# A change to a kernel

A Trainium2 kernel in raw Bass. Each change is traced through the code before it is run; then its result is given, and at the end why.

## The inputs

From the reference program:

~~~python
kernel_name = 'mk_vit_tower_postln_d2_tok_img768_r4_07f5bb'
~~~

The reference program's inputs, by name, type and shape:

~~~text
x: float32 [64, 3, 64, 64]
L0_tok_ln_gamma: float32 [3840]
L0_tok_ln_beta: float32 [3840]
L0_tok_w: float32 [3840, 192]
L0_tok_b: float32 [192]
L0_attn_w_qkv: float32 [576, 192]
L0_attn_w_proj: float32 [192, 192]
L0_attn_b_proj: float32 [192]
L0_ffn_ln1_g: float32 [192]
L0_ffn_ln1_b: float32 [192]
L0_ffn_qkv_w: float32 [192, 576]
L0_ffn_proj_w: float32 [192, 192]
L0_ffn_proj_b: float32 [192]
L0_ffn_ln2_g: float32 [192]
L0_ffn_ln2_b: float32 [192]
L0_ffn_gate_w: float32 [192, 8]
L0_ffn_gate_b: float32 [8]
L0_ffn_w1: float32 [8, 192, 768]
L0_ffn_b1: float32 [8, 768]
L0_ffn_w2: float32 [8, 768, 192]
L0_ffn_b2: float32 [8, 192]
L1_attn_W_in: float32 [192, 768]
L1_attn_conv_w: float32 [384, 1, 4]
L1_attn_conv_b: float32 [384]
L1_attn_W_x: float32 [384, 416]
L1_attn_W_dt: float32 [384, 384]
L1_attn_b_dt: float32 [384]
L1_attn_A_log: float32 [384, 16]
L1_attn_D: float32 [384]
L1_attn_W_out: float32 [384, 192]
L1_ffn_gate_weight: float32 [8, 192]
L1_ffn_gate_bias: float32 [8]
L1_ffn_w1: float32 [8, 128, 192]
L1_ffn_w2: float32 [8, 192, 128]
L1_ffn_w3: float32 [8, 128, 192]
L1_ffn_sw1: float32 [128, 192]
L1_ffn_sw2: float32 [192, 128]
L1_ffn_sw3: float32 [128, 192]
~~~

## The kernel

This version passes the check below. Parts that the changes do not touch are left out, as marked.

~~~python
import concourse.bass as bass
from concourse import mybir
from contextlib import ExitStack
F32 = mybir.dt.float32
BF16 = mybir.dt.bfloat16
ALU = mybir.AluOpType
ACT = mybir.ActivationFunctionType
AX = mybir.AxisListType
IMAGES, CHANNELS, SIDE, PATCH = 64, 3, 64, 16
SEQ = (SIDE // PATCH) ** 2
TOKENS = IMAGES * SEQ
DIM, HEADS = 192, 12
HD = DIM // HEADS
HALF = DIM // 2
HH = HEADS // 2
P = 128
BT = 256
U = BT // P
BLOCKS = TOKENS // BT
# ... lines 20 to 35 left out
C_NEG = C_MASK + 32
C_HEAD = C_NEG + 32
C_TRI = C_HEAD + HH
C_CNT = C_TRI + 64
C_END = C_CNT + PK
# ... lines 41 to 44 left out
        self.sem, self.per = sem, per
    def at(self, i, k):
        return i * self.per + k
# ... lines 48 to 62 left out
def tower(nc, d, out):
    ctx = ExitStack()
    with ctx:
# ... lines 66 to 69 left out
        def signal(name, per=1):
            return Signal(ctx.enter_context(nc.semaphore(name)), per)
        cst = sb("cst", [P, C_END])
        ident = cst[:, C_IDENT:C_IDENT + P]
        mask = cst[:, C_MASK:C_MASK + 32]
        neg = cst[:, C_NEG:C_NEG + 32]
        tri = cst[:, C_TRI:C_TRI + 64].rearrange("p (e f) -> p e f", e=8)
        cnt = cst[0:PR, C_CNT:C_CNT + PK]
# ... lines 78 to 80 left out
        ln12 = sb("ln12", [HALF, 8])
        tokgb = sb("tokgb", [PR, 2, SHIFTS, PK])
        qkv_w = [sb(f"qkv_w{n}", [HALF, 2, 3 * DIM]) for n in range(2)]
        proj_w = [sb(f"proj_w{n}", [HALF, 2, DIM]) for n in range(2)]
        gate0_w = sb("gate0_w", [HALF, 2, EXPERTS])
        w1 = [sb(f"w1_{n}", [HALF, 2, HIDDEN]) for n in range(2)]
# ... lines 87 to 89 left out
        in_w = sb("in_w", [HALF, 2, 2 * INNER])
# ... lines 91 to 94 left out
        gate1_w = sb("gate1_w", [HALF, 2, EXPERTS])
        f1_w = sb("f1_w", [HALF, 2, FFN * INTER])
        f3_w = sb("f3_w", [HALF, 2, FFN * INTER])
# ... lines 98 to 101 left out
        ones = sb("ones", [P, P])
# ... lines 103 to 105 left out
        pick = sb("pick", [HALF, 32], BF16)
        decay = sb("decay", [P, CH, STATE])
        xb = sb("xb", [PR, PK, BT])
        shared = sb("shared", [P, 2 * HH * BT])
        sq = shared[0:PR, 0:PK * BT].rearrange("p (k t) -> p k t", k=PK)
        kx = shared[0:HALF, :].rearrange("p (m h t) -> p m h t", m=2, h=HH)
# ... lines 112 to 120 left out
        hT = sb("hT", [HALF, 2, BT])
        qT = sb("qT", [HALF, 2, BT])
        kT = sb("kT", [HALF, 2, BT])
        vt = sb("vt", [P, U, DIM])
        l1 = sb("l1", [HALF, 2, 2 * BI])
# ... lines 126 to 129 left out
        oT = sb("oT", [HALF, 2, BT])
        h2T = sb("h2T", [HALF, 2, BT])
# ... lines 132 to 140 left out
        h3 = sb("h3", [P, U, DIM])
        h3T = sb("h3T", [HALF, 2, BT])
        h4T = sb("h4T", [HALF, 2, BT])
# ... lines 144 to 146 left out
        at = [0]
# ... lines 148 to 154 left out
        h4, rb = (part(U * DIM).rearrange("p (u e) -> p u e", u=U) for _ in range(2))
# ... lines 156 to 163 left out
        bcT = sb("bcT", [HALF, BT], BF16)
# ... lines 165 to 169 left out
        fin = sb("fin", [P, U, DIM])
# ... lines 171 to 185 left out
        R = [bank(f"ring{n}") for n in range(3)]
        loads = ["cst", "tok", "rows", "attn1", "attn2", "gate0", "scan", "ffn"]
# ... lines 188 to 193 left out
        tok_mm = signal("tok_mm", 2)
# ... lines 195 to 202 left out
        k_ready = signal("k_ready", 2)
        kx_ready, v_ready = signal("kx_ready", 2), signal("v_ready", 2)
# ... lines 205 to 216 left out
        h3_ready = signal("h3_ready")
# ... lines 218 to 221 left out
        dtp_mm, dtp_ready, dt_mm = signal("dtp_mm"), signal("dtp_ready"), signal("dt_mm")
        abs_done, exp_done, sp_ready = signal("abs_done"), signal("exp_done"), signal("sp_ready")
        t_bc, bcT_ready = signal("t_bc"), signal("bcT_ready")
        delta_ready, du_ready = signal("delta_ready"), signal("du_ready")
        STEPS = STATE // 2 * CH
        bcast_mm = signal("bcast_mm", STATE)
        dA_ready, dbu_ready, scan_ready, hc_ready, y_added = (signal(n, STEPS) for n in (
# ... lines 229 to 234 stand in the diff
        f13_mm, sg_ready, gg_ready, fy_mm, fy_taken = (signal(n, FFN) for n in (
            "f13_mm", "sg_ready", "gg_ready", "fy_mm", "fy_taken"))
        fin_ready, fin_free = signal("fin_ready"), signal("fin_free", 16)
        exp_a, neg_a, tokw_part = signal("exp_a"), signal("neg_a"), signal("tokw_part")
        dve_a, dve_m, dve_s, dve_b = (signal("dve_a", 29), signal("dve_m", 15), signal("dve_s", 19),
                                      signal("dve_b", 30))
        block = ctx.enter_context(nc.Block())
        @block.sync
        def _(sp):
            def load(name, *pairs):
                for dst, src in pairs:
                    sp.dma_start(dst, src).then_inc(ld[name].sem, 16)
            def load_x(i):
                sp.dma_start(xb[:, :, :].rearrange("p k t -> p (k t)"),
                             d["x"][bass.ds(i, 1), :, :].rearrange("a p n -> (a p) n")
                             ).then_inc(x_loaded.sem, 16)
            def load_experts(i):
                for e in range(EXPERTS + 1):
                    if e < EXPERTS:
                        if e >= 2:
                            sp.wait_ge(hid_mm.sem, hid_mm.at(i, (e - 1) * HM // 2))
                        elif not first(i):
                            sp.wait_ge(hid_mm.sem, hid_mm.at(i, 0))
                        sp.dma_start(w1[e % 2][:, :, :], d["w1"][e, :, :, :]).then_inc(w1_loaded[e % 2].sem, 16)
                    if e:
                        p = e - 1
                        if p >= 2:
                            sp.wait_ge(y_mm.sem, y_mm.at(i, p - 1))
                        elif not first(i):
                            sp.wait_ge(y_mm.sem, y_mm.at(i, 0))
                        sp.dma_start(w2[p % 2][:, :, :], d["w2"][p, :, :, :]).then_inc(w2_loaded[p % 2].sem, 16)
            sp.sem_inc(fin_free.sem, 16)
            load("cst", (cst[:, :], d["cst"]), (tokgb[:, :, :, :], d["tokgb"]))
            for s in range(SHIFTS):
                load("tok", (wraw[:, s, :, :], d["tok_w"][:, s, :, :]))
            load_x(0)
            load("rows", (rows[:, :], d["rows"].partition_broadcast(P)), (ln12[:, :], d["ln12"]),
                 (cols[:, :, :], d["cols"]), (b1[:, :], d["b1"]))
            load("attn1", (qkv_w[0][:, :, :], d["qkv1"]), (proj_w[0][:, :, :], d["proj1"]))
            load("attn2", (qkv_w[1][:, :, :], d["qkv2"]), (proj_w[1][:, :, :], d["proj2"]))
            load("gate0", (gate0_w[:, :, :], d["gate0"]), (b2[:, :], d["b2"]))
            load("scan", (in_w[:, :, :], d["in_w"]), (x_w[:, :, :], d["x_w"]),
                 (dt_w[:, :, :], d["dt_w"]), (out_w[:, :, :], d["out_w"]))
            load("ffn", (gate1_w[:, :, :], d["gate1"]), (f1_w[:, :, :], d["f1"]), (f3_w[:, :, :], d["f3"]),
                 (f2_w[:, :, :], d["f2"]))
            sp.wait_ge(tok_mm.sem, tok_mm.at(0, 2))
            load_x(1)
            load_experts(0)
            with sp.Fori(1, BLOCKS - 1) as i:
                sp.wait_ge(tok_mm.sem, tok_mm.at(i, 2))
                load_x(i + 1)
                load_experts(i)
            load_experts(BLOCKS - 1)
            sp.wait_ge(fin_free.sem, fin_free.at(BLOCKS, 16))
        @block.tensor
        def _(pe):
            def mm(o, l, r, first=True, last=True):
                return nc.tensor.matmul(o, l, r, start=first, stop=last)
            def turn(src, dst, sig):
                for h in range(2):
                    for u in range(U):
                        ins = nc.tensor.transpose(dst[0:HALF, h * BT + u * P:h * BT + (u + 1) * P],
                                                  src[:, u, h * HALF:(h + 1) * HALF], ident)
# ... lines 298 to 300 left out
            loaded("cst", 2)
            loaded("tok", SHIFTS)
            pe.wait_ge(ready.sem, 1)
            for s in range(SHIFTS):
                for k in range(PK):
                    ins = mm(X0[:, 0:DIM], tokgb[:, 1, s, k:k + 1].broadcast_to([PR, P]), wraw[:, s, k, :],
# ... lines 307 to 309 left out
            for k in range(PK):
                ins = mm(X1[:, 0:DIM], ones[0:PR, :], tokw[:, k, 0:DIM], k == 0, k == PK - 1)
            ins.then_inc(colsum_mm.sem, 1)
            for name, n in (("attn1", 2), ("attn2", 2)):
                loaded(name, n)
            def tok(a):
                pe.wait_ge(x_loaded.sem, x_loaded.at(a, 16))
                pe.wait_ge(ready.sem, 2)
                for u in range(U):
                    for k in range(PK):
# ... lines 320 to 325 stand in the diff
                        at = U * (DIM + 1) + u
                        ins = mm(X0[:, at:at + 1], sq[:, k, u * P:(u + 1) * P], cnt[:, k:k + 1],
                                 k == 0, k == PK - 1)
                ins.then_inc(tok_mm.sem, 1)
            def turn_input(n, a):
                pe.wait_ge(h_a.sem, h_a.at(a, n + 1))
                turn((h0, z)[n], X1, t_a)
            def queries_keys(n, a):
                pe.wait_ge(tc_a.sem, tc_a.at(a, 2 * n + 1))
                for part, bank_ in ((0, X0), (1, X1)):
                    for m in range(2):
                        at = part * DIM + m * HALF
                        for kk in range(2):
                            ins = mm(bank_[0:HALF, m * BT:(m + 1) * BT], qkv_w[n][:, kk, at:at + HALF],
# ... lines 340 to 348 left out
            def scores(n, a):
                pe.wait_ge(kx_ready.sem, kx_ready.at(a, n + 1))
                pe.wait_ge(v_ready.sem, v_ready.at(a, n + 1))
                for u, bank_ in ((0, X0), (1, X1)):
                    for g in range(4):
                        at = u * P + 32 * g
                        for m in range(2):
                            ins = mm(bank_[32 * g:32 * g + 32, m * HH * 32:(m + 1) * HH * 32],
                                     qT[:, m, at:at + 32], kx[:, m, :, at:at + 32])
# ... lines 358 to 413 left out
            def expert_out(e, m):
                pe.wait_ge(w2_loaded[e % 2].sem, w2_loaded[e % 2].at(m, 16 * (e // 2 + 1)))
                pe.wait_ge(hid_ready.sem, hid_ready.at(m, (e + 1) * HM // 2))
                if e == 0:
                    pe.wait_ge(acc0_ready.sem, acc0_ready.at(m, 1))
                else:
                    pe.wait_ge(y_taken.sem, y_taken.at(m, e))
                for u in range(U):
                    for k in range(HM):
                        ins = mm(Y[:, u * DIM:(u + 1) * DIM], he[e % 2][:, k, u * P:(u + 1) * P],
                                 w2[e % 2][:, k, :], k == 0, k == HM - 1)
                ins.then_inc(y_mm.sem, 1)
            def turn_h3(m):
                pe.wait_ge(h3_ready.sem, h3_ready.at(m, 1))
                turn(h3, X0, t_h3)
# ... lines 429 to 459 left out
            def turn_bc(m):
                pe.wait_ge(bc3_ready.sem, bc3_ready.at(m, 1))
                for u in range(U):
                    ins = nc.tensor.transpose(Yb[0:HALF, u * P:(u + 1) * P],
# ... lines 464 to 466 left out
            def spread(e, b):
# ... lines 468 to 470 left out
                for part in range(2):
# ... lines 472 to 475 left out
                    for k in range(2):
                        s = part * STATE + 2 * e + k
                        ins = mm(R[(2 * e + part) % 3][:, k * BT:(k + 1) * BT],
                                 pick[:, s:s + 1].broadcast_to([HALF, P]), bcT[:, :])
                    ins.then_inc(bcast_mm.sem, 1)
            def scan_out(b):
                pe.wait_ge(yz_ready.sem, yz_ready.at(b, 1))
                for u in range(U):
                    for c in range(CH):
                        ins = mm(R[1][:, u * DIM:(u + 1) * DIM], yy[:, c, u * P:(u + 1) * P], out_w[:, c, :],
                                 c == 0, c == CH - 1)
                ins.then_inc(out_mm.sem, 1)
            def turn_h4(b):
                pe.wait_ge(h4_ready.sem, h4_ready.at(b, 1))
                turn(h4, R[2], t_h4)
            def gate1(b):
                pe.wait_ge(h4T_ready.sem, h4T_ready.at(b, 1))
                for u in range(U):
                    for kk in range(2):
                        ins = mm(R[0][:, u * 8:u * 8 + 8], h4T[:, kk, u * P:(u + 1) * P], gate1_w[:, kk, :],
                                 kk == 0, kk == 1)
                ins.then_inc(gate1_mm.sem, 1)
            def ffn_in(e, b):
# ... lines 499 to 502 left out
                for at, w in ((0, f1_w), (BT, f3_w)):
                    for kk in range(2):
                        ins = mm(R[(e + 1) % 2][:, at:at + BT], w[:, kk, e * INTER:(e + 1) * INTER],
                                 h4T[:, kk, :], kk == 0, kk == 1)
                ins.then_inc(f13_mm.sem, 1)
            def ffn_out(e, b):
                pe.wait_ge(gg_ready.sem, gg_ready.at(b, e + 1))
                if e:
                    pe.wait_ge(fy_taken.sem, fy_taken.at(b, e))
                for u in range(U):
                    ins = mm(R[2][:, u * DIM:(u + 1) * DIM], gg[e % 2][:, u * P:(u + 1) * P], f2_w[:, e, :])
                ins.then_inc(fy_mm.sem, 1)
# ... lines 515 to 526 stand in the diff
                    turn_input(0, a)
                if b is not None:
                    spread(1, b)
                if m is not None:
                    gate_bias(m)
                    expert_out(0, m)
                if a is not None:
                    queries_keys(0, a)
# ... lines 535 to 540 left out
                if m is not None:
                    expert_out(1, m)
# ... lines 543 to 550 left out
                if m is not None:
                    expert_out(2, m)
# ... lines 553 to 560 left out
                if m is not None:
                    expert_out(3, m)
# ... lines 563 to 570 left out
                if m is not None:
                    expert_out(4, m)
# ... lines 573 to 580 left out
                if m is not None:
                    expert_out(5, m)
                if a is not None:
                    weigh_values(1, a)
                if m is not None:
                    hidden(7, m)
                if a is not None:
                    turn_heads(1, a)
                if b is not None:
                    spread(7, b)
                if m is not None:
# ... lines 592 to 606 stand in the diff
                if b is not None:
                    ffn_in(0, b)
                    ffn_in(1, b)
                    ffn_out(0, b)
                    ffn_in(2, b)
                    ffn_out(1, b)
                    ffn_in(3, b)
                    ffn_out(2, b)
# ... lines 615 to 636 left out
            with pe.Fori(1, BLOCKS - 1) as i:
                step(i + 1, i, i - 1)
            step(None, BLOCKS - 1, BLOCKS - 2)
            step(None, None, BLOCKS - 1)
        @block.scalar
        def _(act):
            act.wait_ge(ld["cst"].sem, 32)
            act.wait_ge(ld["rows"].sem, 64)
            def two(ap):
                return ap.rearrange("p (u e) -> p u e", u=U)
            def two96(bank_):
                return bank_[0:HALF, :].rearrange("p (h t) -> p h t", h=2)
# ... lines 649 to 654 left out
            def squares(a):
                act.wait_ge(x_loaded.sem, x_loaded.at(a, 16))
                act.activation(sq[:, :, :], xb[:, :, :], ACT.Square).then_inc(sq_ready.sem, 1)
# ... lines 658 to 666 left out
            def queries_keys(a):
                act.wait_ge(qk_mm.sem, qk_mm.at(a, 2))
                act.activation(qT[:, :, :], two96(X0), ACT.Copy).then_inc(q_ready.sem, 1)
                act.activation(kT[:, :, :], two96(X1), ACT.Copy).then_inc(k_ready.sem, 1)
            def values(n, a):
                act.wait_ge(v_mm.sem, v_mm.at(a, n + 1))
                act.activation(vt[:, :, :], two(X0[:, 0:U * DIM]), ACT.Copy).then_inc(v_ready.sem, 1)
            def heads_out(a):
                act.wait_ge(pv_mm.sem, pv_mm.at(a, 1))
                act.activation(ot[:, :, :], two(X0[:, 0:U * DIM]), ACT.Copy).then_inc(o_ready.sem, 1)
# ... lines 677 to 697 left out
            def turned_h3(m):
                act.wait_ge(t_h3.sem, t_h3.at(m, 1))
                act.activation(h3T[:, :, :], two96(X0), ACT.Copy).then_inc(h3T_ready.sem, 1)
# ... lines 701 to 737 left out
            def turned_bc(m):
                act.wait_ge(t_bc.sem, t_bc.at(m, 1))
                act.activation(bcT[:, :], Yb[0:HALF, 0:BT], ACT.Copy).then_inc(bcT_ready.sem, 1)
# ... lines 741 to 754 left out
            def turned_h4(b):
                act.wait_ge(t_h4.sem, t_h4.at(b, 1))
                act.activation(h4T[:, :, :], two96(R[2]), ACT.Copy).then_inc(h4T_ready.sem, 1)
            def gate1_tanh(b):
                act.wait_ge(gate1_mm.sem, gate1_mm.at(b, 1))
                act.activation(th[:, :, :], two(R[0][:, 0:16]), ACT.Tanh, scale=0.5).then_inc(th_ready.sem, 1)
            def ffn_silu(e, b):
                act.wait_ge(f13_mm.sem, f13_mm.at(b, e + 1))
# ... lines 763 to 781 stand in the diff
                if m is not None:
                    gelu(1, m)
                if a is not None:
                    turned_h0(a)
                if b is not None:
                    decays(1, b)
                if m is not None:
# ... lines 789 to 817 left out
                if a is not None:
                    softmax_exp(a)
                if b is not None:
                    decays(6, b)
                if m is not None:
                    gelu(7, m)
                if a is not None:
# ... lines 825 to 834 stand in the diff
                if b is not None:
                    ffn_silu(0, b)
                    ffn_silu(1, b)
                if m is not None:
                    u_silu(m)
                if b is not None:
                    ffn_silu(2, b)
# ... lines 842 to 847 left out
                if m is not None:
                    bc_exp(m)
                    softplus(m)
                if b is not None:
                    ffn_silu(6, b)
                if m is not None:
                    turned_bc(m)
# ... lines 855 to 861 stand in the diff
                step(i + 1, i, i - 1)
            step(None, BLOCKS - 1, BLOCKS - 2)
            step(None, None, BLOCKS - 1)
        @block.vector
        def _(dve):
            V = nc.vector
            ca, cm, cs, cb = (Chain(dve, s) for s in (dve_a, dve_m, dve_s, dve_b))
            V.memset(ones[:, :], 1.0)
# ... lines 870 to 873 left out
            dve.wait_ge(ld["cst"].sem, 32)
            V.tensor_copy(tokw[:, :, DIM:DIM + 1], cnt.unsqueeze(2))
# ... lines 876 to 879 left out
            dve.wait_ge(ld["tok"].sem, 16 * SHIFTS)
            for s in range(SHIFTS):
                for k in range(PK):
                    gain, w, o = tokgb[:, 0, s, k:k + 1], wraw[:, s, k, :], tokw[:, k, 0:DIM]
                    if s == 0:
                        ins = V.tensor_scalar(o, w, gain, None, ALU.mult)
                    else:
                        ins = V.scalar_tensor_tensor(out=o, in0=w, scalar=gain, in1=o, op0=ALU.mult, op1=ALU.add)
# ... lines 888 to 893 left out
            V.tensor_tensor(tok_bw[:, :], X0[:, 0:DIM], tok_b, ALU.add)
# ... lines 895 to 898 left out
            V.tensor_scalar(decay[:, :, :], decay[:, :, :], -1.0, None, ALU.mult).then_inc(neg_a.sem, 1)
            def norm(i, ch, src, dst, k, var, rs, bufs, done):
# ... lines 901 to 908 left out
                V.tensor_scalar(ve_[:, :], mv_[:, :, 1], EPS, None, ALU.add).then_inc(var.sem, 1)
                dve.wait_ge(rs.sem, rs.at(i, k))
                for u in range(U):
                    ins = V.tensor_scalar(dst[:, u, :], src[:, u, :], mv_[:, u, 0:1], rstd_[:, u:u + 1],
                                          ALU.subtract, ALU.mult)
# ... lines 914 to 918 left out
            def two(ap):
                return ap.rearrange("p (u e) -> p u e", u=U)
            def tok(a):
                ca.start(a)
                dve.wait_ge(tok_mm.sem, tok_mm.at(a, 2))
                sums = X0[:, DIM:2 * (DIM + 1):DIM + 1]
                ca.link(V.tensor_scalar(mv[:, :, 0], sums, -1.0 / PATCH_DIM, None, ALU.mult))
                ca.link(V.tensor_tensor(mv[:, :, 1], mv[:, :, 0], mv[:, :, 0], ALU.mult))
                ca.link(V.scalar_tensor_tensor(out=ve[:, :], in0=X0[:, U * (DIM + 1):U * (DIM + 1) + U], scalar=1.0 / PATCH_DIM,
                                               in1=mv[:, :, 1], op0=ALU.mult, op1=ALU.subtract))
                V.tensor_scalar(ve[:, :], ve[:, :], EPS, None, ALU.add).then_inc(var_a.sem, 1)
                for u in range(U):
                    n = ca.step(V.scalar_tensor_tensor(
                        out=tmp[:, u, :], in0=tok_cs[:, :], scalar=mv[:, u, 0:1],
                        in1=X0[:, u * (DIM + 1):u * (DIM + 1) + DIM], op0=ALU.mult, op1=ALU.add))
                ca.after(n)
                dve.wait_ge(rstd_a.sem, rstd_a.at(a, 1))
                for u in range(U):
                    ins = V.scalar_tensor_tensor(out=h0[:, u, :], in0=tmp[:, u, :], scalar=rstd[:, u:u + 1],
                                                 in1=tok_bw[:, :], op0=ALU.mult, op1=ALU.add)
                ins.then_inc(h_a.sem, 1)
            def qk_l1(a):
                dve.wait_ge(qk_mm.sem, qk_mm.at(a, 1))
                for n, b in ((0, X0), (1, X1)):
                    last = ca.step(V.tensor_reduce(
                        l1[:, :, n * BI:(n + 1) * BI], b[0:HALF, :].rearrange("p (m b n) -> p m b n", m=2, b=BI),
                        AX.X, ALU.add, apply_absolute_value=True))
                ca.after(last)
                ca.link(V.tensor_scalar(l1[:, :, :], l1[:, :, :], 1e-12, None, ALU.max))
                ca.link(V.reciprocal(l1[:, :, :], l1[:, :, :]))
                for n, b, o, sig in ((1, X1, kT, k_ready), (0, X0, qT, q_ready)):
                    for m in range(2):
                        ins = V.tensor_tensor(
                            o[:, m, :].rearrange("p (b n) -> p b n", b=BI),
# ... lines 953 to 958 stand in the diff
                    ins = V.transpose(pbd[r, :, r], pm[r, :, :, :].rearrange("p u h j -> p (u h) j"))
                ins.then_inc(pbd_ready.sem, 1)
            def linear_mask(a):
                dve.wait_ge(s_mm.sem, s_mm.at(a, 1))
                for u, b in ((0, X0), (1, X1)):
                    n = ca.step(V.tensor_tensor(
                        pm[:, u, :, :], b[:, 0:HEADS * 32].rearrange("p (h j) -> p h j", h=HEADS),
                        mask.unsqueeze(1).broadcast_to([P, HEADS, 32]), ALU.mult))
                ca.after(n)
                to_block_diagonal()
            def after_linear(a):
                dve.wait_ge(proj_mm.sem, proj_mm.at(a, 1))
                dve.wait_ge(h0b_ready.sem, h0b_ready.at(a, 1))
                ca.link(V.tensor_tensor(tmp[:, :, :], two(X0[:, 0:U * DIM]), hb[:, :, :], ALU.add))
# ... lines 973 to 975 left out
            def softmax_in(a):
                dve.wait_ge(s_mm.sem, s_mm.at(a, 2))
                for u, b in ((0, X0), (1, X1)):
                    n = ca.step(V.tensor_tensor(
                        pm[:, u, :, :], b[:, 0:HEADS * 32].rearrange("p (h j) -> p h j", h=HEADS),
                        neg.unsqueeze(1).broadcast_to([P, HEADS, 32]), ALU.add))
# ... lines 982 to 984 left out
                V.tensor_tensor(flat, flat, mx[:, :].unsqueeze(2).broadcast_to([P, U * HEADS, 32]),
                                ALU.subtract).then_inc(sm_in.sem, 1)
            def softmax_out(a):
                flat = pm[:, :, :, :].rearrange("p u h j -> p (u h) j")
                dve.wait_ge(sm_out.sem, sm_out.at(a, 1))
                to_block_diagonal()
                ca.link(V.tensor_reduce(mx[:, :], flat, AX.X, ALU.add))
                ca.link(V.reciprocal(mx[:, :], mx[:, :]))
            def heads_out(a):
                dve.wait_ge(pv_mm.sem, pv_mm.at(a, 2))
                V.tensor_tensor(ot[:, :, :].rearrange("p u (h d) -> p (u h) d", h=HEADS),
                                X0[:, 0:U * DIM].rearrange("p (x d) -> p x d", d=HD),
                                mx[:, :].unsqueeze(2).broadcast_to([P, U * HEADS, HD]), ALU.mult
                                ).then_inc(o_ready.sem, 1)
            def after_softmax(a):
                dve.wait_ge(proj_mm.sem, proj_mm.at(a, 2))
                dve.wait_ge(h1b_ready.sem, h1b_ready.at(a, 1))
                V.tensor_tensor(xm[:, :, :], two(X0[:, 0:U * DIM]), hb[:, :, :], ALU.add).then_inc(xm_ready.sem, 1)
# ... lines 1003 to 1005 left out
            def ranks(ch, vals, n, rk_, req_, rank_):
                a = vals.unsqueeze(2).broadcast_to([P, U, n, n])
                b = vals.unsqueeze(3).broadcast_to([P, U, n, n])
                ch.step(V.tensor_tensor(rk_[:, :, 0:n, 0:n], a, b, ALU.is_gt))
                ch.link(V.tensor_tensor(req_[:, :, 0:n, 0:n], a, b, ALU.is_equal))
                ch.link(V.tensor_tensor(req_[:, :, 0:n, 0:n], req_[:, :, 0:n, 0:n],
                                        tri[:, 0:n, 0:n].unsqueeze(1).broadcast_to([P, U, n, n]), ALU.mult))
                ch.link(V.tensor_tensor(rk_[:, :, 0:n, 0:n], rk_[:, :, 0:n, 0:n], req_[:, :, 0:n, 0:n], ALU.add))
                ch.link(V.tensor_reduce(rank_[:, :, 0:n], rk_[:, :, 0:n, 0:n], AX.X, ALU.add))
                ch.link(V.tensor_scalar(rank_[:, :, 0:n], rank_[:, :, 0:n], 1.5, None, ALU.is_lt))
            def over8(ap):
                return ap.broadcast_to([P, U, 8])
            def gate(m):
                cm.start(m)
                dve.wait_ge(gate_mm.sem, gate_mm.at(m, 1))
                cm.link(V.tensor_tensor(lg[:, :, :], two(Y[:, 0:16]), gate0_b.unsqueeze(1).broadcast_to([P, U, 8]),
                                        ALU.add))
# ... lines 1023 to 1026 left out
                cm.link(V.tensor_tensor(cw[:, :, :], ge[:, :, :], rank[:, :, :], ALU.mult))
                cm.link(V.tensor_reduce(g1[:, :, :], cw[:, :, :], AX.X, ALU.add))
                cm.link(V.reciprocal(g1[:, :, :], g1[:, :, :]))
                V.tensor_tensor(cw[:, :, :], cw[:, :, :], over8(g1[:, :, :]), ALU.mult).then_inc(cw_ready.sem, 1)
            def gate_bias(m):
# ... lines 1032 to 1035 left out
                V.tensor_tensor(acc[:, :, :], two(Y[:, 0:U * DIM]), acc[:, :, :], ALU.add
                                ).then_inc(acc0_ready.sem, 1)
            def add_expert(e, m):
# ... lines 1039 to 1043 left out
                for u in range(U):
                    ins = V.scalar_tensor_tensor(out=acc[:, u, :], in0=Y[:, u * DIM:(u + 1) * DIM],
                                                 scalar=cw[:, u, e:e + 1], in1=acc[:, u, :],
                                                 op0=ALU.mult, op1=ALU.add)
                ins.then_inc(y_taken.sem, 1)
            def after_experts(m):
                dve.wait_ge(y_taken.sem, y_taken.at(m, EXPERTS))
                norm(m, cm, acc, h3, 1, var_m, rstd_m, mb, h3_ready)
                cm.end()
            uc4 = uc.rearrange("p c (b n) -> p c b n", b=BI)
            def conv(m):
# ... lines 1055 to 1057 left out
                for k in range(TAPS):
                    for c in range(CH):
# ... lines 1060 to 1062 left out
                        if k == 0:
                            ins = V.tensor_scalar(uc4[:, c, :, :], src, w, None, ALU.mult)
                        else:
                            ins = V.scalar_tensor_tensor(out=uc4[:, c, :, :], in0=src, scalar=w, in1=uc4[:, c, :, :],
                                                         op0=ALU.mult, op1=ALU.add)
# ... lines 1068 to 1071 left out
            def bc_split(m):
                dve.wait_ge(bc_mm.sem, bc_mm.at(m, 1))
                src = two(Y[:, 0:64])
                cs.step(V.tensor_copy(bcf[:, :, STATE:], src[:, :, STATE:]))
                cs.link(V.tensor_reduce(bm[:, :, :], src[:, :, 0:STATE], AX.X, ALU.max))
                V.tensor_tensor(bd[:, :, :], src[:, :, 0:STATE], bm[:, :, :].broadcast_to([P, U, STATE]),
                                ALU.subtract).then_inc(bc_in.sem, 1)
            def bc_parts(m):
                dve.wait_ge(bc_out.sem, bc_out.at(m, 1))
                cs.link(V.tensor_reduce(bm[:, :, :], be[:, :, :], AX.X, ALU.add))
                cs.link(V.reciprocal(bm[:, :, :], bm[:, :, :]))
                cs.link(V.tensor_tensor(bcf[:, :, 0:STATE], be[:, :, :], bm[:, :, :].broadcast_to([P, U, STATE]),
                                        ALU.mult))
# ... lines 1085 to 1089 left out
            def softplus(m):
                dve.wait_ge(sp_ready.sem, sp_ready.at(m, 1))
                V.tensor_tensor(delta[:, :, :], delta[:, :, :], dab[:, :, :], ALU.add).then_inc(delta_ready.sem, 1)
                cs.end()
            def wide(ap):
                return ap.unsqueeze(1).broadcast_to([P, 2, BT])
            def flat2(ap):
                return ap.rearrange("p (k t) -> p k t", k=2)
            def scan_step(n, stage, b):
                sp2, c = divmod(n, CH)
                if stage == 0:
# ... lines 1101 to 1106 left out
                    V.tensor_tensor(flat2(hs[n % SLOTS][:, :]), flat2(R[2 * sp2 % 3][:, :]), wide(du[:, c, :]),
                                    ALU.mult).then_inc(dbu_ready.sem, 1)
                elif stage == 1:
                    dve.wait_ge(dbu_ready.sem, dbu_ready.at(b, n + 1))
                    dve.wait_ge(dA_ready.sem, dA_ready.at(b, n + 1))
                    V.tensor_tensor_scan(hs[n % SLOTS][:, :], dA[n % 3][:, :, :].rearrange("p x n -> p (x n)"),
                                         hs[n % SLOTS][:, :], 0.0, ALU.mult, ALU.add
                                         ).then_inc(scan_ready.sem, 1)
                else:
# ... lines 1116 to 1118 left out
                    V.tensor_tensor(hs[n % SLOTS][:, :], hs[n % SLOTS][:, :], R[(2 * sp2 + 1) % 3][:, :], ALU.mult
                                    ).then_inc(hc_ready.sem, 1)
            def scan_part(e, b):
                for n in range(CH * e, CH * e + CH):
                    scan_step(n, 0, b)
                    if n >= 1:
                        scan_step(n - 1, 1, b)
                    if n >= 2:
                        scan_step(n - 2, 2, b)
                if e == STATE // 2 - 1:
                    scan_step(STEPS - 1, 1, b)
                    scan_step(STEPS - 2, 2, b)
# ... lines 1131 to 1138 stand in the diff
                dve.wait_ge(th_ready.sem, th_ready.at(b, 1))
                cb.link(V.tensor_scalar(sc[:, :, :], th[:, :, :], 0.5, 0.5, ALU.mult, ALU.add))
                cb.link(V.tensor_tensor(sbias[:, :, :], sc[:, :, :], gate1_b.unsqueeze(1).broadcast_to([P, U, 8]),
                                        ALU.add))
                pairs = sbias[:, :, :].rearrange("p u (g k) -> p u g k", k=2)
                cb.link(V.tensor_tensor(gs[:, :, :], pairs[:, :, :, 0], pairs[:, :, :, 1], ALU.add))
                ranks(cb, gs[:, :, :], 4, b_rk, b_req, b_rank)
                cb.link(V.tensor_scalar(gr[:, :, :], b_rank[:, :, 0:4], 1.0, FAR, ALU.subtract, ALU.mult))
                cb.link(V.tensor_tensor(pairs, pairs, gr[:, :, :].unsqueeze(3).broadcast_to([P, U, 4, 2]), ALU.add))
                ranks(cb, sbias[:, :, :], 8, b_rk, b_req, b_rank)
                cb.link(V.tensor_tensor(cw2[:, :, :], sc[:, :, :], b_rank[:, :, :], ALU.mult))
                cb.link(V.tensor_reduce(b_g1[:, :, :], cw2[:, :, :], AX.X, ALU.add))
                cb.link(V.tensor_scalar(b_g1[:, :, :], b_g1[:, :, :], 1e-6, None, ALU.add))
                cb.link(V.reciprocal(b_g1[:, :, :], b_g1[:, :, :]))
                cb.link(V.tensor_tensor(cw2[:, :, :], cw2[:, :, :], over8(b_g1[:, :, :]), ALU.mult))
            def ffn_mul(e, b):
# ... lines 1155 to 1157 left out
                V.tensor_tensor(gg[e % 2][:, :], sg[e % 2][:, :], R[(e + 1) % 2][:, BT:2 * BT], ALU.mult
                                ).then_inc(gg_ready.sem, 1)
            def ffn_add(e, b):
                dve.wait_ge(fy_mm.sem, fy_mm.at(b, e + 1))
                if e == 0:
                    V.tensor_tensor(rb[:, :, :], two(R[2][:, 0:U * DIM]), h4[:, :, :], ALU.add
                                    ).then_inc(fy_taken.sem, 1)
                else:
                    dve.wait_ge(fy_taken.sem, fy_taken.at(b, e))
                    for u in range(U):
                        ins = V.scalar_tensor_tensor(out=rb[:, u, :], in0=R[2][:, u * DIM:(u + 1) * DIM],
                                                     scalar=cw2[:, u, e - 1:e], in1=rb[:, u, :],
                                                     op0=ALU.mult, op1=ALU.add)
                    ins.then_inc(fy_taken.sem, 1)
            def back_end(b):
                dve.wait_ge(fy_taken.sem, fy_taken.at(b, FFN))
                dve.wait_ge(fin_free.sem, fin_free.at(b, 16))
                norm(b, cb, rb, fin, 2, var_b, rstd_b, bb, fin_ready)
                cb.end()
            def step(a, m, b):
                if m is not None:
                    gate(m)
                if b is not None:
                    scan_part(0, b)
                if a is not None:
                    tok(a)
                if m is not None:
                    gate_bias(m)
                if b is not None:
# ... lines 1187 to 1192 stand in the diff
                    scan_part(2, b)
                if a is not None:
                    linear_mask(a)
                if m is not None:
                    add_expert(1, m)
                if b is not None:
                    scan_part(3, b)
                if m is not None:
                    add_expert(2, m)
                if a is not None:
                    after_linear(a)
                if b is not None:
# ... lines 1205 to 1220 stand in the diff
                    heads_out(a)
                if b is not None:
                    scan_part(7, b)
                if m is not None:
# ... lines 1225 to 1236 stand in the diff
                if b is not None:
                    ffn_mul(0, b)
                    ffn_mul(1, b)
                    ffn_add(0, b)
                    ffn_mul(2, b)
                    ffn_add(1, b)
                    ffn_mul(3, b)
# ... lines 1244 to 1267 left out
            with dve.Fori(1, BLOCKS - 1) as i:
                step(i + 1, i, i - 1)
            step(None, BLOCKS - 1, BLOCKS - 2)
            step(None, None, BLOCKS - 1)
        @block.gpsimd
        def _(pool):
            G = nc.gpsimd
            pool.wait_ge(ready.sem, 1)
            pool.wait_ge(ld["rows"].sem, 64)
            pool.wait_ge(ld["cst"].sem, 32)
            def power(var, rs, src, dst, k, i):
                pool.wait_ge(var.sem, var.at(i, k))
                G.tensor_tensor(dst[:, :], src[:, :], half_neg[:, :], ALU.pow).then_inc(rs.sem, 1)
            def power_a(k, a):
                power(var_a, rstd_a, ve, rstd, k, a)
            def power_m(m):
# ... lines 1284 to 1301 stand in the diff
                pool.wait_ge(xm_ready.sem, xm_ready.at(i, 1))
                G.tensor_tensor(acc[:, :, :], h1[:, :, :], xm[:, :, :], ALU.add).then_inc(hx_ready.sem, 1)
            def step_times_u(i):
                pool.wait_ge(delta_ready.sem, delta_ready.at(i, 1))
                pool.wait_ge(u_ready.sem, u_ready.at(i, 1))
                G.tensor_tensor(du[:, :, :], delta[:, :, :], uu[:, :, :], ALU.mult).then_inc(du_ready.sem, 1)
            def add_states(e, i):
                for c in range(CH):
# ... lines 1310 to 1312 left out
                    if e:
                        pool.wait_ge(y_added.sem, y_added.at(i, n - CH + 1))
                        G.tensor_tensor(a, a, b, ALU.add).then_inc(pair_added.sem, 1)
                        pool.wait_ge(pair_added.sem, pair_added.at(i, n - CH + 1))
                        G.tensor_tensor(yy[:, c, :], yy[:, c, :], a, ALU.add).then_inc(y_added.sem, 1)
                    else:
                        G.tensor_tensor(yy[:, c, :], a, b, ALU.add).then_inc(y_added.sem, 1)
            def gate_y(i):
                pool.wait_ge(y_added.sem, y_added.at(i, STEPS))
# ... lines 1322 to 1327 stand in the diff
                    power_a(1, a)
# ... lines 1329 to 1337 stand in the diff
                    power_a(2, a)
                    power_a(3, a)
                    add_bias(h1, h1_ready, 1, proj2_b, hb, h1b_ready, a)
# ... lines 1341 to 1362 stand in the diff
                step(i + 1, i, i - 1)
            step(None, BLOCKS - 1, BLOCKS - 2)
            step(None, None, BLOCKS - 1)
def laid_out(x, weights):
    import numpy as np
    def halves(w):
        return w.reshape(2, HALF, -1).transpose(1, 0, 2)
    def chunks(w, k):
# ... lines 1371 to 1380 left out
    px = px.reshape(BLOCKS, BI, PK, PR, SEQ).transpose(0, 3, 2, 1, 4).reshape(BLOCKS, PR, PK * BT)
# ... lines 1382 to 1386 left out
    at = rows.reshape(SHIFTS, PK, PR).transpose(2, 0, 1)
    def patch(v):
        return np.pad(v, ((0, 1),) + ((0, 0),) * (v.ndim - 1))[at]
    cst = np.zeros((P, C_END), np.float32)
    p = np.arange(P)[:, None]
    cst[:, C_IDENT:C_IDENT + P] = np.eye(P)
    same = (p % 32) // SEQ == np.arange(32) // SEQ
    cst[:, C_MASK:C_MASK + 32] = same
    cst[:, C_NEG:C_NEG + 32] = np.where(same, 0.0, -FAR)
    cst[:, C_HEAD:C_HEAD + HH] = p // HD == np.arange(HH)
    cst[:, C_TRI:C_TRI + 64] = (np.arange(8) < np.arange(8)[:, None]).reshape(1, 64)
    cst[0:PR, C_CNT:C_CNT + PK] = (at < PATCH_DIM).sum(1)
    cols = np.concatenate([w["L1_attn_conv_w"].reshape(INNER, TAPS), w["L1_attn_conv_b"][:, None],
                           w["L1_attn_b_dt"][:, None], w["L1_attn_A_log"]], 1)
    ln12 = np.concatenate([w["L0_ffn_" + n].reshape(2, HALF).T for n in ("ln1_g", "ln1_b", "ln2_g", "ln2_b")], 1)
# ... lines 1402 to 1404 left out
    return {
        "x": px, "cst": cst,
# ... lines 1407 to 1415 left out
        "w1": w["L0_ffn_w1"].reshape(EXPERTS, 2, HALF, HIDDEN).transpose(0, 2, 1, 3),
# ... lines 1417 to 1423 left out
def kernel(**inputs):
# ... lines 1425 to 1435 left out
    out = nc.dram_tensor("out", (BLOCKS, U, P, DIM), F32, kind="ExternalOutput").ap()
# ... lines 1437 to 1439 left out
~~~

## The check

Each version is built for the chip and then run in the instruction-level simulator with its race detector on. The run must end, and the outputs must be finite and agree with the reference within bounds. A version can fail by a data race, a semaphore race, a deadlock, NaN or inf, wrong values, a read of memory that it has not written, or a refusal by the build. The simulator fills memory that was never written with NaN and refuses most reads of bytes that still belong to an earlier tile.

## Change 1, to the kernel above

~~~diff
--- before.py
+++ after.py
@@ -229,6 +229,7 @@
             "dA_ready", "dbu_ready", "scan_ready", "hc_ready", "y_added"))
         pair_added = signal("pair_added", STEPS - CH)
         yz_ready, out_mm, h3_used = signal("yz_ready"), signal("out_mm"), signal("h3_used")
+        kept = signal("kept")
         var_b, rstd_b = signal("var_b", 2), signal("rstd_b", 2)
         h4_ready, t_h4, h4T_ready = signal("h4_ready"), signal("t_h4"), signal("h4T_ready")
         gate1_mm, th_ready = signal("gate1_mm"), signal("th_ready")
@@ -320,6 +321,7 @@
                         ins = mm(X0[:, u * (DIM + 1):(u + 1) * (DIM + 1)], xb[:, k, u * P:(u + 1) * P],
                                  tokw[:, k, :], k == 0, k == PK - 1)
                 ins.then_inc(tok_mm.sem, 1)
+            def tok_squares(a):
                 pe.wait_ge(sq_ready.sem, sq_ready.at(a, 1))
                 for u in range(U):
                     for k in range(PK):
@@ -515,12 +517,15 @@
             def step(a, m, b):
                 if m is not None:
                     turn_z2(m)
+                if a is not None:
+                    tok(a)
+                if m is not None:
                     hidden(0, m)
                     gate(m)
                 if b is not None:
                     spread(0, b)
                 if a is not None:
-                    tok(a)
+                    tok_squares(a)
                 if m is not None:
                     hidden(1, m)
                 if a is not None:
@@ -592,15 +597,14 @@
                     expert_out(6, m)
                 if a is not None:
                     project(1, a)
+                if m is not None:
+                    expert_out(7, m)
                 if b is not None:
                     scan_out(b)
                 if m is not None:
-                    expert_out(7, m)
+                    turn_h3(m)
                 if b is not None:
                     turn_h4(b)
-                if m is not None:
-                    turn_h3(m)
-                if b is not None:
                     gate1(b)
                 if m is not None:
                     xz(m)
@@ -763,19 +767,15 @@
                 if e >= 2:
                     act.wait_ge(gg_ready.sem, gg_ready.at(b, e - 1))
                 act.activation(sg[e % 2][:, :], R[(e + 1) % 2][:, 0:BT], ACT.Silu).then_inc(sg_ready.sem, 1)
-            def store(b):
-                act.wait_ge(fin_ready.sem, fin_ready.at(b, 1))
-                act.dma_start(out[bass.ds(b, 1), :, :, :].rearrange("a u p e -> (a p) u e"), fin[:, :, :]
-                              ).then_inc(fin_free.sem, 16)
             act.activation(decay[:, :, :], cols[:, :, TAPS + 2:], ACT.Exp).then_inc(exp_a.sem, 1)
             act.wait_ge(neg_a.sem, 1)
             def step(a, m, b):
                 if m is not None:
                     turned_z2(m)
+                if a is not None:
+                    squares(a)
+                if m is not None:
                     gelu(0, m)
-                if a is not None:
-                    squares(a)
-                if m is not None:
                     gate_exp(m)
                 if b is not None:
                     decays(0, b)
@@ -825,10 +825,10 @@
                     turned_heads(1, a)
                 if b is not None:
                     decays(7, b)
+                if m is not None:
+                    turned_h3(m)
+                if b is not None:
                     turned_h4(b)
-                if m is not None:
-                    turned_h3(m)
-                if b is not None:
                     gate1_tanh(b)
                 if m is not None:
                     xz(m)
@@ -855,7 +855,6 @@
                 if b is not None:
                     ffn_silu(7, b)
                     ffn_silu(8, b)
-                    store(b)
             step(0, None, None)
             step(1, 0, None)
             with act.Fori(1, BLOCKS - 1) as i:
@@ -953,6 +952,12 @@
                             b[0:HALF, m * BT:(m + 1) * BT].rearrange("p (b n) -> p b n", b=BI),
                             l1[:, m, n * BI:(n + 1) * BI].unsqueeze(2).broadcast_to([HALF, BI, SEQ]), ALU.mult)
                     ins.then_inc(sig.sem, 1)
+            def spread_keys(n, a):
+                dve.wait_ge(k_ready.sem, k_ready.at(a, n + 1))
+                for h in range(HH):
+                    ins = V.tensor_scalar(kx[:, :, h, :], kT[:, :, :], cst[0:HALF, C_HEAD + h:C_HEAD + h + 1],
+                                          None, ALU.mult)
+                ins.then_inc(kx_ready.sem, 1)
             def to_block_diagonal():
                 for g in range(4):
                     r = slice(32 * g, 32 * g + 32)
@@ -1131,8 +1136,9 @@
                     scan_step(STEPS - 1, 2, b)
             def after_scan(b):
                 cb.start(b)
+                dve.wait_ge(kept.sem, kept.at(b, 1))
                 dve.wait_ge(out_mm.sem, out_mm.at(b, 1))
-                V.tensor_tensor(rb[:, :, :], two(R[1][:, 0:U * DIM]), h3[:, :, :], ALU.add).then_inc(h3_used.sem, 1)
+                V.tensor_tensor(rb[:, :, :], two(R[1][:, 0:U * DIM]), rb[:, :, :], ALU.add).then_inc(h3_used.sem, 1)
                 dve.wait_ge(h3_used.sem, h3_used.at(b, 1))
                 norm(b, cb, rb, h4, 1, var_b, rstd_b, bb, h4_ready)
             def gate1(b):
@@ -1187,6 +1193,7 @@
                     scan_part(1, b)
                 if a is not None:
                     qk_l1(a)
+                    spread_keys(0, a)
                 if m is not None:
                     add_expert(0, m)
                 if b is not None:
@@ -1205,16 +1212,17 @@
                     scan_part(4, b)
                 if m is not None:
                     add_expert(3, m)
+                if a is not None:
+                    spread_keys(1, a)
                 if b is not None:
                     scan_part(5, b)
                 if m is not None:
                     add_expert(4, m)
                 if a is not None:
                     softmax_in(a)
+                    softmax_out(a)
                 if b is not None:
                     scan_part(6, b)
-                if a is not None:
-                    softmax_out(a)
                 if m is not None:
                     add_expert(5, m)
                 if a is not None:
@@ -1225,12 +1233,11 @@
                     add_expert(6, m)
                 if a is not None:
                     after_softmax(a)
-                if b is not None:
-                    after_scan(b)
                 if m is not None:
                     add_expert(7, m)
                     after_experts(m)
                 if b is not None:
+                    after_scan(b)
                     gate1(b)
                 if m is not None:
                     conv(m)
@@ -1284,18 +1291,17 @@
                 power(var_m, rstd_m, vem, rstdm, 1, m)
             def power_b(k, b):
                 power(var_b, rstd_b, veb, rstdb, k, b)
+            def store(b):
+                pool.wait_ge(fin_ready.sem, fin_ready.at(b, 1))
+                pool.dma_start(out[bass.ds(b, 1), :, :, :].rearrange("a u p e -> (a p) u e"), fin[:, :, :]
+                              ).then_inc(fin_free.sem, 16)
             def add_bias(src, sig, k, row, dst, done, i):
                 pool.wait_ge(sig.sem, sig.at(i, k))
                 G.tensor_tensor(dst[:, :, :], src[:, :, :], row.unsqueeze(1).broadcast_to([P, U, DIM]), ALU.add
                                 ).then_inc(done.sem, 1)
-            def spread_keys(n, i):
-                pool.wait_ge(k_ready.sem, k_ready.at(i, n + 1))
-                G.tensor_tensor(kx[:, :, 0, :], kT[:, :, :],
-                                cst[0:HALF, C_HEAD:C_HEAD + 1].unsqueeze(2).broadcast_to([HALF, 2, BT]), ALU.mult)
-                for h in range(1, HH):
-                    ins = G.tensor_scalar(kx[:, :, h, :], kT[:, :, :], cst[0:HALF, C_HEAD + h:C_HEAD + h + 1],
-                                          None, ALU.mult)
-                ins.then_inc(kx_ready.sem, 1)
+            def keep_residual(b):
+                pool.wait_ge(h3_ready.sem, h3_ready.at(b, 1))
+                G.tensor_tensor(rb[:, :, :], h3[:, :, :], h3[:, :, :], ALU.max).then_inc(kept.sem, 1)
             def sum_residuals(i):
                 if not first(i):
                     pool.wait_ge(h3_ready.sem, h3_ready.at(i, 0))
@@ -1322,6 +1328,8 @@
                 pool.wait_ge(z_ready.sem, z_ready.at(i, 1))
                 G.tensor_tensor(yy[:, :, :], yy[:, :, :], sz[:, :, :], ALU.mult).then_inc(yz_ready.sem, 1)
             def step(a, m, b):
+                if b is not None:
+                    keep_residual(b)
                 if m is not None:
                     sum_residuals(m)
                 if a is not None:
@@ -1329,9 +1337,6 @@
                     add_bias(h0, h_a, 1, proj1_b, hb, h0b_ready, a)
                 if b is not None:
                     add_states(0, b)
-                if a is not None:
-                    spread_keys(0, a)
-                if b is not None:
                     add_states(1, b)
                     add_states(2, b)
                 if a is not None:
@@ -1341,22 +1346,21 @@
                 if b is not None:
                     add_states(3, b)
                     add_states(4, b)
-                if a is not None:
-                    spread_keys(1, a)
-                if b is not None:
                     add_states(5, b)
                     add_states(6, b)
                     add_states(7, b)
                     gate_y(b)
                 if a is not None:
                     power_a(4, a)
+                if m is not None:
+                    power_m(m)
                 if b is not None:
                     power_b(1, b)
                 if m is not None:
-                    power_m(m)
                     step_times_u(m)
                 if b is not None:
                     power_b(2, b)
+                    store(b)
             step(0, None, None)
             step(1, 0, None)
             with pool.Fori(1, BLOCKS - 1) as i:
~~~

### Trace

1. The diff in order.
- Signals: `kept` is added, one count per block.
- PE `tok`: split. `tok` fills X0 columns 0..385. `tok_squares` waits `sq_ready` and fills X0 columns 386 and 387.
- PE `step`, head: `tok(a)` moves between `turn_z2(m)` and `hidden(0, m)`. `tok_squares(a)` follows `spread(0, b)`.
- PE `step`, tail: `expert_out(7, m)`, `scan_out(b)`, `turn_h3(m)`, `turn_h4(b)`, `gate1(b)`. Banks Y, R[1], X0, R[2], R[0].
- ACT: `store` is removed with its wait on `fin_ready`. `squares(a)` moves ahead of `gelu(0, m)`. `turned_h3` moves ahead of `turned_h4`.
- DVE: `spread_keys` is new (kT, cst, kx). `after_scan` waits `kept` and reads rb instead of h3. `softmax_out` precedes `scan_part(6)`. `after_scan` follows `after_experts(m)`.
- Pool: `store` is added, `spread_keys` is removed, and `keep_residual(b)` copies h3 to rb at the head of the step. `power_m(m)` moves ahead of `power_b(1, b)`.

2. X0 counts. U = 2 and DIM = 192, so `tok` writes 2 × 193 = 386 fp32 columns and `tok_squares` writes columns 386 and 387, within 512. The Trainium skill's PSUM page says a starting matmul clears written bits and leaves data. The first groups are closed when the later ones start, so their sums survive. DVE waits `tok_mm.at(a, 2)` before reading either part. This closes.

3. Does xb get overwritten early? SP waits `tok_mm.at(i, 2)`. The second increment comes from `tok_squares`, behind `sq_ready`. Both PE's and ACT's reads of xb are therefore over. This closes.

4. Who orders the earlier `tok(a)` against prior readers of X0? Its waits are `x_loaded` and `ready` 2. Formerly `hidden(0, m)` and `spread(0, b)` stood in front on PE, with waits on later-stage results. Now only `turn_z2(m)` does. Its target bank, its waits, and the bank of the dt product are left out. If either used X0 with an ACT or DVE reader still running, this would be a race. The place stays open.

5. DVE `spread_keys(0, a)`: the operand kT is [96, 2, 256]; the scalar is `cst[0:HALF, C_HEAD + h:...]`, a [96, 1] pointer; the output is kx. All are SBUF and start at partition 0, which is legal. The wait is `k_ready.at(a, 1)`, raised by `qk_l1` just before. HH = 6 writes end in one `kx_ready`, and a head's output is never the next head's input. kx aliases sq through `shared`; PE reads sq in `tok_squares(a)`, before the `qk_mm` that `qk_l1` waits for. MATMULs complete in order, so that overlap closes.

6. `spread_keys(1, a)` waits `k_ready.at(a, 2)`, which ACT raises after `qk_mm` 2. PE issues that after `scores(0, a)`, the last reader of the first kx. Can it hang in front of `scan_part(5)`? `spread(5, b)` needs R[1] (last used by spread 3, part 1) and R[2] (last used by spread 4, part 0). `scan_part(4)` has finished both uses. `expert_out(4, m)` needs `y_taken` 4, given by `add_expert(3, m)`, already issued. No cycle shows.

7. `softmax_out(a)` ahead of `scan_part(6, b)` waits `sm_out`. ACT issues `softmax_exp(a)` before `decays(6, b)`. Decays of part 5 (n = 15..17) need dA slots freed by scans 12..14, and scan 14 is issued in `scan_part(5)`. No cycle.

8. Tail order. `after_experts(m)` needs `power_m(m)`, now issued before `power_b(1, b)`. `after_scan(b)` follows on DVE. PE's `turn_h3(m)` waits `h3_ready(m)`, then `turn_h4(b)` waits `h4_ready(b)`. ACT has the same order. The four queues agree, so no deadlock.

9. h3 lifetime. `keep_residual(b)` waits `h3_ready.at(b, 1)` and reads h3. `after_experts(m)` rewrites h3 only after `rstd_m`, raised by a later Pool instruction. The Trainium skill's GPSIMD page says each core serves its own partitions in order and completion needs all eight, so every core has finished its share of the copy. This closes.

10. rb between blocks. `back_end(b-1)` reads rb and ends with `fin_ready`. Pool's `store(b-1)` waits for it before the next `keep_residual(b)`. Named accesses to rb are ordered, and `kept` orders the copy before `after_scan`. `fin_free` still gains 16 per store, and `back_end` waits `fin_free.at(b, 16)`.

11. What bytes is rb? It is `h4, rb = (part(U * DIM)...)`, carved from a region with a running offset `at = [0]`, unlike h3 and fin, which are `sb(...)`. The body of `part` is left out. Formerly rb was first written in `after_scan(b)`, after `out_mm(b)`, and last read in `back_end(b)`, so it lived only in the tail. Now it holds h3 from the head of the step through the eight scan parts and the whole attention stage. Is the region shared? `shared` is declared `[P, 2 * HH * BT]`, yet both printed views use fewer rows: `shared[0:PR, ...]` and `shared[0:HALF, :]`. PR is below P by `ones[0:PR, :]`. A full-height view probably exists. fin, which must outlive the tail during its DMA, is kept out of `part`. Both facts fit a tail-only overlay.

12. If `part` carves `shared` and starts with h4 and rb, they take columns 0..767 of 3072. kx covers every column on partitions 0..95, and sq covers the first PK × 256. Loop trip i = 2 (a = 3, b = 1): Pool writes rb at the head, ACT's `squares(3)` writes sq, then DVE's `spread_keys` writes kx, all before `after_scan(1)` reads rb. `squares(3)` waits only `x_loaded` and stands behind `turned_z2`; no wait on `kept` orders it with the Pool write. An overlay on the scan slots would fail alike, since `scan_step(0, 0, b)` has no printed wait on `kept`.

13. The removed ACT store matters too. Its `act.wait_ge(fin_ready.sem, ...)` put the next `squares(a)` behind `back_end(b)`'s reads of rb. Nothing printed in ACT's stream replaces it, and `squares` is issued even earlier. Under the same overlay, ACT's sq write would race with DVE's rb reads.

14. First and last trips. Steps (0, None, None) and (1, 0, None) call no `keep_residual`. The loop's first trip, i = 1, has b = 0: `h3_ready.at(0, 1)` is met. The last step (None, None, BLOCKS - 1) runs no front stage, so the exposure is in the loop.

15. Weighing. Queue order, counts and operand legality hold. The serious exposure is the longer life of rb in a carved region, joined by ACT's lost wait and the early `tok(a)` write to X0. All depend on lines left out, so none is certain. The storage evidence makes unordered access to shared SBUF more likely than not, and the race detector would meet it before values are compared. The forecast is a data race, held with moderate confidence.

Verdict before the run: it fails with a data race (chance of passing: 40 in 100).

### Result

The version was refused by the build.

~~~text
AssertionError: tensor_tensor on nc.gpsimd: max with in0 dt.float32, in1 dt.float32 and out dt.float32 has no Pool-engine datapath: with a floating-point out the Pool engine runs only pow, or add, subtract and mult on floating-point inputs (neuron-cc: NCC_IBIR766 "the Pool engine only supports pow/add/subtract/mult for float TensorTensor", or NCC_IXCG966 / NCC_IXCG083 when in0 is a 32- or 64-bit integer); use nc.vector.tensor_tensor
  line 1279, in tower: @block.gpsimd
  line 1367, in _: step(i + 1, i, i - 1)
  line 1332, in step: keep_residual(b)
  line 1304, in keep_residual: G.tensor_tensor(rb[:, :, :], h3[:, :, :], h3[:, :, :], ALU.max).then_inc(kept.sem, 1)
~~~

## Trying a fix

The message refuses a `tensor_tensor` on `nc.gpsimd` with `max` and dt.float32 operands: with a floating-point output the Pool engine runs only pow, add, subtract and mult. Change 1 set it off in `keep_residual`, which takes `ALU.max` of `h3` with itself as a copy. The other printed Pool `tensor_tensor` calls use pow, add or mult. The repair needs a Pool instruction that copies: `tensor_copy`. The place matters too: `rb` comes from `part`, likely shared storage, and the copy would have to live there through the whole scan. `fin` is a separate `sb` tile, idle from the store of block b - 1 until `back_end(b)`. So the copy goes to `fin` after `fin_free.at(b, 16)`, and `after_scan` adds from it.

~~~diff
--- before.py
+++ after.py
@@ -1139,5 +1139,5 @@
                 dve.wait_ge(kept.sem, kept.at(b, 1))
                 dve.wait_ge(out_mm.sem, out_mm.at(b, 1))
-                V.tensor_tensor(rb[:, :, :], two(R[1][:, 0:U * DIM]), rb[:, :, :], ALU.add).then_inc(h3_used.sem, 1)
+                V.tensor_tensor(rb[:, :, :], two(R[1][:, 0:U * DIM]), fin[:, :, :], ALU.add).then_inc(h3_used.sem, 1)
                 dve.wait_ge(h3_used.sem, h3_used.at(b, 1))
                 norm(b, cb, rb, h4, 1, var_b, rstd_b, bb, h4_ready)
@@ -1302,5 +1302,6 @@
             def keep_residual(b):
                 pool.wait_ge(h3_ready.sem, h3_ready.at(b, 1))
-                G.tensor_tensor(rb[:, :, :], h3[:, :, :], h3[:, :, :], ALU.max).then_inc(kept.sem, 1)
+                pool.wait_ge(fin_free.sem, fin_free.at(b, 16))
+                G.tensor_copy(fin[:, :, :], h3[:, :, :]).then_inc(kept.sem, 1)
             def sum_residuals(i):
                 if not first(i):
~~~

A copy has no arithmetic operation to refuse. The initial 16 and one 16 per store give 16b + 16 before block b's copy, so the new wait ends and orders the copy after the store's read. `kept` orders it before `after_scan`, and `h3_used` orders that read before `back_end` rewrites `fin`. The early `tok(a)` on X0 and the wait that ACT lost may still hide a race behind left-out lines. A pass is somewhat more likely than not. Chance of passing: 62 in 100.

The patched version stopped with an error in the simulator.

~~~text
RuntimeError: Attempt to update semaphore #204 fin_free in software dma but it must start at 0 and instead its value is 16
~~~

### A second try, on top of the first

The first fault is gone: the build accepts the copy, and a fault behind it now shows. Change 1 moved `store` from ACT to Pool, so `fin_free` is now raised by a software DMA. Such a semaphore must be 0 at its first DMA, as the Trainium skill's DMA page also asks, yet `sp.sem_inc(fin_free.sem, 16)` has set it to 16 before `store(0)`. The repair must count stores alone and still protect `fin`. Without the seed, the count after store b is 16b + 16. A Pool wait for `fin_free.at(b, 16)` right after that DMA puts the next `keep_residual` behind it. `kept` carries that order to DVE before `back_end`, so the wait there goes. SP's last wait becomes `fin_free.at(BLOCKS, 0)`. The store stays on Pool.

~~~diff
--- before.py
+++ after.py
@@ -265,5 +265,4 @@
                             sp.wait_ge(y_mm.sem, y_mm.at(i, 0))
                         sp.dma_start(w2[p % 2][:, :, :], d["w2"][p, :, :, :]).then_inc(w2_loaded[p % 2].sem, 16)
-            sp.sem_inc(fin_free.sem, 16)
             load("cst", (cst[:, :], d["cst"]), (tokgb[:, :, :, :], d["tokgb"]))
             for s in range(SHIFTS):
@@ -287,5 +286,5 @@
                 load_experts(i)
             load_experts(BLOCKS - 1)
-            sp.wait_ge(fin_free.sem, fin_free.at(BLOCKS, 16))
+            sp.wait_ge(fin_free.sem, fin_free.at(BLOCKS, 0))
         @block.tensor
         def _(pe):
@@ -1178,5 +1177,4 @@
             def back_end(b):
                 dve.wait_ge(fy_taken.sem, fy_taken.at(b, FFN))
-                dve.wait_ge(fin_free.sem, fin_free.at(b, 16))
                 norm(b, cb, rb, fin, 2, var_b, rstd_b, bb, fin_ready)
                 cb.end()
@@ -1296,4 +1294,5 @@
                 pool.dma_start(out[bass.ds(b, 1), :, :, :].rearrange("a u p e -> (a p) u e"), fin[:, :, :]
                               ).then_inc(fin_free.sem, 16)
+                pool.wait_ge(fin_free.sem, fin_free.at(b, 16))
             def add_bias(src, sig, k, row, dst, done, i):
                 pool.wait_ge(sig.sem, sig.at(i, k))
@@ -1302,5 +1301,4 @@
             def keep_residual(b):
                 pool.wait_ge(h3_ready.sem, h3_ready.at(b, 1))
-                pool.wait_ge(fin_free.sem, fin_free.at(b, 16))
                 G.tensor_copy(fin[:, :, :], h3[:, :, :]).then_inc(kept.sem, 1)
             def sum_residuals(i):
~~~

`fin_free` is 0 at the first software DMA and reaches 16 times BLOCKS after the last, the value SP awaits. Pool waits for each store before it copies into `fin` again, so its read is over, and no wait asks for more than has been issued. The simulator stopped at the first store, so later trips are untested: `tok(a)` on X0 and the wait that ACT lost may still race. A pass is more likely than not. Chance of passing: 72 in 100.

The patched version passed the check.

The run confirms that both faults are cured for the check; the patched version was not run on a chip. It does not prove that `fin` was needed: that choice rested on a guess at the left-out `part`, and `rb` with `tensor_copy` was not run. The last patch also moves a wait: Pool now stands at each store until it lands, where change 1 had the wait on DVE in `back_end`. In the last step SP's own wait already covers that store.

## Why change 1 failed

The deciding rule comes from the first message: a Pool `tensor_tensor` with a floating-point output has only `pow`, `add`, `subtract` and `mult`. Before the change the residual was read straight from `h3` by DVE, so no copy on Pool was needed.

The second rule comes from the simulator: a semaphore raised by a software DMA starts at 0. Before the change ACT issued the store, which made it a hardware DMA, and that version passed the check with the seed from `sp.sem_inc`.

On a chip. The build refuses this version, so no program exists and nothing reaches a chip.

The trace in hindsight. Step 1 reduced the new instruction to "`keep_residual(b)` copies h3 to rb" and dropped its operation. Steps 9 and 10 checked only its order. Step 5 tested operand legality for the DVE `spread_keys` alone, yet step 15 concluded "Queue order, counts and operand legality hold".

Step 10 checked that `fin_free` still gains 16 per store, but not that the store had moved to a queue with software descriptors while SP still seeded its semaphore. The removed ACT `store` and the line `sp.sem_inc(fin_free.sem, 16)` were both printed.

Steps 11 to 13 built a race on a guessed overlay of rb, and step 15 ranked it first. The failing build never reached that question, and the patched version does not settle it for the long-lived copy, since it holds the residual in `fin`. It does keep the early `tok(a)`, the early `squares(a)` and the store off ACT, and the race detector reported nothing there.

To carry over. When a change adds a Pool `tensor_tensor`, check the ALU operation against the engine and the operand dtypes before tracing order: by the first message, a floating-point output allows only `pow`, or `add`, `subtract` and `mult` on floating-point inputs. When a change moves a DMA to Pool, check also that its semaphore is 0 at the first DMA.
